# A change to a kernel

A Trainium2 kernel in raw Bass. Each change is traced through the code before it is run; then its result is given, and at the end why.

## The inputs

From the reference program:

~~~python
kernel_name = 'mk_gnn_preln_d1_gnn_r32_9c816e'
~~~

The reference program's inputs, by name, type and shape:

~~~text
x: float32 [3125, 128]
src: int32 [103125]
dst: int32 [103125]
edge_attr_16: float32 [103125, 16]
L0_gnn_W1: float32 [5, 256, 256]
L0_gnn_B1: float32 [5, 256]
L0_gnn_BNW: float32 [5, 256]
L0_gnn_BNB: float32 [5, 256]
L0_gnn_W2: float32 [5, 128, 256]
L0_gnn_B2: float32 [5, 128]
L0_gnn_EW: float32 [5, 128, 16]
L0_gnn_EB: float32 [5, 128]
~~~

## The kernel

This version passes the check below. Parts that the changes do not touch are left out, as marked.

~~~python
import concourse.bass as bass
from concourse import mybir
from contextlib import ExitStack
P = 128
N_NODES, D = 3125, 128
N_EDGES, EDGE_F = 103125, 16
HID = 2 * D
LAYERS = 5
EPS = 1e-5
NODE_TILES = -(-N_NODES // P)
LAST_ROWS = N_NODES - (NODE_TILES - 1) * P
REC = 1 + EDGE_F
GW = 3
SG = 6
SC = SG * GW
COLS = 25 * 7 * SC
STRIPS = COLS // SC
GROUPS = COLS // GW
CHUNKS = 7
CW = COLS // CHUNKS
CSTRIPS = CW // SC
WIN_G = P
WIN = 2 * P
STEP = 8
AW = NODE_TILES * GW
AP = AW + 1
SLOTS = 2
DST_SLOTS = 2
CNT_BANKS = 3
FIRSTS = -(-N_EDGES // WIN) - 1
LIN = (FIRSTS + 1) * WIN
PAIRS = LIN + WIN
FAR = 1 << 20
STRIPS0, GB = 10, 126
BLOCK0 = STRIPS0 * SG
BLOCKS = 1 + -(-(GROUPS - BLOCK0) // GB)
KEYG = BLOCK0 + (BLOCKS - 1) * GB
CHUNK_GROUPS = GROUPS // CHUNKS
OV = 2
KEYS = KEYG + OV * CHUNKS
ROW_TILES = 33
RUN = 11
TILES = ROW_TILES * NODE_TILES
STEPS = -(-(-(-N_EDGES // P)) // RUN)
DW = 40
LEAD = 6
ATTR_PARTS = ((0, 2), (2, 4), (4, 9), (9, 16), (16, 25))
DST_ROWS = (13, 12)
ORDER = -(-N_EDGES // P)
SELF_TILE = TILES
BATCH = 5
PAD_TILES = TILES + NODE_TILES
BATCHES = PAD_TILES // BATCH
UNITS = -(-NODE_TILES // 4)
UW = 4 * P
TERMS = 6
SK = TERMS * REC
PIECES = 2
# ... lines 59 to 64 stand in the diff
ACT = mybir.ActivationFunctionType
F32, BF16, FP16, I32 = mybir.dt.float32, mybir.dt.bfloat16, mybir.dt.float16, mybir.dt.int32
AX = mybir.AxisListType
W1A, W2T, B1, BNW, BNB, B2 = 0, 256, 512, 514, 516, 518
WP_COLS = 646
W1B, EWB = 0, 256
MP_COLS = 256 + SK
PLUS1, S_A, S_B, M_A, M_B, EPSC, ZERO, STACK = 0, 1, 2, 3, 4, 5, 6, 8
C_COLS = STACK + SK
ds = bass.ds
STAGE, DST_AT, TAB_AT, X_AT, ATTR_AT = 616, 1640, 1706, 1772, 2028
SUMS_AT, SQUARES_AT, SHIFT_AT, NORM_AT = 7, 20, 34, 36
PICK_AT, OV_KEYS_AT, CHECK_AT = 32, 45, 74
PAIR = 2
OV_AT = (56, 60, 74, 98, 124, 148, 170)
SPARE_ROWS, LO_AT = 6, 2250
AGG0_AT, AGG0_SPAN = 68, 106
class Steps:
    def __init__(self, engine, sem, base=0):
        self.engine, self.sem, self.base, self.n = engine, sem, base, 0
    def then(self, ins):
        self.n += 1
        ins.then_inc(self.sem, 1)
        self.engine.wait_ge(self.sem, self.base + self.n)
def in_block(b):
    return BLOCK0 if b == 0 else GB
def base_of(b):
    return 0 if b == 0 else BLOCK0 + (b - 1) * GB
def block_of(u):
    return 0 if u < STRIPS0 else 1 + (u - STRIPS0) // (GB // SG)
def starts_strip(b):
    return b + 6 if b >= 2 else -1
def keys_strip(b):
    return 2 * b + 14 if b >= 2 else 3
def strip_at(u):
    return u + sum(at <= u for at in OV_AT)
def batch_at(u):
    return u // PAIR + sum(at <= u for at in OV_AT)
def overflow_batch(c):
    return OV_AT[c] // PAIR + sum(at < OV_AT[c] for at in OV_AT)
def last_counted(n):
    for c in range(CHUNKS):
        if overflow_batch(c) == n:
            return overflow_at(c)
    return max(strip_at(u) for u in range(STRIPS) if batch_at(u) == n)
def overflow_at(c):
    return OV_AT[c] + sum(at < OV_AT[c] for at in OV_AT)
def window_of(i, q):
    return P * (i // 3) + 43 * (i % 3) + 4 * q - 17
def last_step(c):
    return max(i for i in range(STEPS) if window_of(i, 0) < (c + 1) * CW)
def step_strip(i):
    return max(i - LEAD, 0)
def ln_tiles(u, at):
    return range(2 * (u - at), min(2 * (u - at) + 2, NODE_TILES)) if at <= u else ()
def diag_pieces():
    pieces = []
    for k in range(NODE_TILES):
        a, end = k * P, min((k + 1) * P, COLS)
        while a < end:
            b = min(end, (a // CW + 1) * CW)
            pieces.append((k, a, b))
            a = b
    return pieces
def agg0_steps(u):
    n = CHUNKS * NODE_TILES - NODE_TILES
    return [(j // NODE_TILES, j % NODE_TILES) for j in range(n) if AGG0_AT + j * AGG0_SPAN // n == u]
def gin_program(nc, x, first, dst_lin, pair_lin, order, dst_win, src, dst, attr, consts, wpack, mpack, out, rest_dram, starts, picks):
    assert COLS % CHUNKS == 0 and CW % SC == 0 and CHUNKS % 2 == 1 and UNITS % 2 == 1
    assert SG * AW <= 512 and PAD_TILES % BATCH == 0 and TILES * P >= N_EDGES and STEPS * RUN <= TILES
    with ExitStack() as whole:
        def sem(name):
            return whole.enter_context(nc.semaphore(name))
        def sb(ctx, name, shape, dt):
            return ctx.enter_context(nc.sbuf_tensor(name, shape, dt))
        banks = [whole.enter_context(nc.psum_tensor(f"bank{i}", [P, 512], F32)) for i in range(8)]
        adj_t = sb(whole, "adj", [P, NODE_TILES * COLS], BF16)
        adj = adj_t[:, :].rearrange("p (k c) -> p k c", k=NODE_TILES)
        hp_t = sb(whole, "h_pieces", [P, NODE_TILES * PIECES * D], FP16)
        hp = hp_t[:, :].rearrange("p (k s f) -> p k s f", k=NODE_TILES, s=PIECES)
# ... lines 145 to 153 left out
        def half_of(s):
            return hp[UPPER * s:UPPER * s + LAST_ROWS, NODE_TILES - 1, 0, :]
# ... lines 156 to 159 left out
        def rest_view(c, w):
            return h1[:, 0, :].bitcast(BF16)[:, ds(c * (2 * LW), w)]
# ... lines 162 to 178 left out
        with ExitStack() as ctx:
# ... lines 180 to 184 left out
            iota_lo = sb(ctx, "iota_lo", [P, P], BF16)
# ... lines 186 to 211 left out
            a_oh = [carve(PAIR * SG * AP) for _ in range(SLOTS)]
            key_lo = carve(KEYS * 2).rearrange("p (g t) -> p g t", t=2)
            sums = agg0[0:REC, 0:CW]
            at = CW
            dst_oh = agg0[:, at:at + DST_SLOTS * RUN * DW].rearrange("p (b x) -> p b x", b=DST_SLOTS)
            at += DST_SLOTS * RUN * DW
            piece = agg0[0:SK, at:at + CW // 2].bitcast(BF16)
            at += CW // 2
            iota_d = agg0[:, at:at + DW]
            assert at + DW <= 4 * CW and LO_AT >= 5 * CW
# ... lines 222 to 233 left out
            ov_lo = adj[0:CHUNKS, SPARE_ROWS - 1, ATTR_AT:ATTR_AT + n_ov]
            ov_a = adj[0:CHUNKS, SPARE_ROWS - 1, ATTR_AT + n_ov:ATTR_AT + 2 * n_ov]
# ... lines 236 to 245 left out
            def lo_st(b):
                return adj[0:in_block(b), 2 * b + 1, STAGE + 4 * WIN_G:STAGE + 5 * WIN_G]
            def a_st(b):
                return adj[0:in_block(b), 2 * b + 1, STAGE + 5 * WIN_G:STAGE + 6 * WIN_G]
# ... lines 250 to 257 left out
            def squares(k):
                return adj[:, 21 + k // 8, STAGE + k % 8 * D:STAGE + (k % 8 + 1) * D]
# ... lines 260 to 279 left out
            s_iota = sem("iotas_made")
# ... lines 281 to 321 left out
            cnt_ps, att_ps, stack_ps, agg0_ps = banks[0:CNT_BANKS], banks[3:5], banks[5], banks[6:8]
            PIECES_OWN = diag_pieces()
            def out_view(u):
                return adj[:, :, ds(u * SC, SC)].rearrange("p k (g m) -> p k g m", g=SG)
# ... lines 326 to 332 left out
            def own_before(c):
                return sum(b <= (c + 1) * CW for _, _, b in PIECES_OWN)
            def agg0_products(k, c, bank, stop):
                for s in pieces_of(k):
                    last = nc.tensor.matmul(bank[:, 0:CW], hp[:, k, s, :], adj[:, k, ds(c * CW, CW)],
# ... lines 338 to 347 left out
            with nc.Block() as block:
                @block.sync
                def _(sp):
# ... lines 351 to 393 left out
                    for c in range(CHUNKS):
# ... lines 395 to 398 left out
                        sp.dma_start(adj[UPPER:UPPER + LAST_ROWS, NODE_TILES - 1, c * CW:(c + 1) * CW],
                                     adj[0:LAST_ROWS, NODE_TILES - 1, c * CW:(c + 1) * CW]).then_inc(s_copy, 16)
                    sp.wait_ge(s_copy, 16 * CHUNKS)
                @block.gpsimd
                def _(pool):
# ... lines 404 to 407 left out
                    nc.gpsimd.iota(thr[:, BLOCKS:BLOCKS + 1], [[0, 1]], base=0, channel_multiplier=CW,
# ... lines 409 to 415 left out
                    nc.gpsimd.iota(iota_lo[:, :], [[1, P]], base=0, channel_multiplier=0,
                                   allow_small_or_imprecise_dtypes=True)
                    nc.gpsimd.iota(iota_d, [[1, DW]], base=0, channel_multiplier=0,
                                   allow_small_or_imprecise_dtypes=True).then_inc(s_iota, 1)
# ... lines 420 to 438 left out
                    def low_piece(i):
                        pool.wait_ge(s_hi, i + 1)
                        nc.gpsimd.tensor_tensor(units(hp, i)[:, :, 1, :], units(x_st, i), units(hp, i)[:, :, 0, :],
                                                ALU.subtract).then_inc(hp_done, 1)
                    def add_own(n):
                        k, a, b = PIECES_OWN[n]
                        pool.wait_ge(s_ev, strip_at(-(-b // SC) - 1) + 1)
                        nc.gpsimd.tensor_tensor(adj[:, k, a:b], adj[:, k, a:b], ident[:, a - k * P:b - k * P],
                                                ALU.add).then_inc(s_own, 1)
                    def add_overflow(c):
                        if c == 0:
                            pool.wait_ge(s_pcol, 16)
                        cols = [pool.value_load(ov_col[0:1, n:n + 1], min_val=c * CW, max_val=(c + 1) * CW - GW)
# ... lines 452 to 456 left out
                        for i, col in enumerate(cols):
                            nc.gpsimd.tensor_tensor(adj[:, :, ds(col, GW)], adj[:, :, ds(col, GW)],
# ... lines 459 to 491 left out
                def _(dve):
# ... lines 493 to 551 left out
                    def one_hots(n, g, tiles):
                        if n >= SLOTS:
                            dve.wait_ge(s_cnt, last_counted(n - SLOTS) + 1)
                        equal(lo_oh[n % SLOTS][:, 0:tiles * P], iota_lo, key_lo[:, g:g + tiles], P, tiles)
# ... lines 556 to 571 left out
                    dve.wait_ge(s_iota, 1)
# ... lines 573 to 616 left out
                            dve.wait_ge(s_hi, UNITS)
                            V.tensor_tensor(half_of(1), x_st[0:LAST_ROWS, NODE_TILES - 1, :], half_of(0),
                                            ALU.subtract).then_inc(hp_done, 1)
                        if u == CHECK_AT:
                            dve.wait_ge(s_order, 32)
                            dve.wait_ge(s_step, STEPS)
                            steps.then(V.tensor_scalar(beyond, rel_d, 0.0, None, ALU.add, ALU.max, accum_out=off[:, :]))
                            steps.then(V.tensor_scalar(beyond, rel_d, 0.0, None, ALU.add, ALU.min, accum_out=at_least[:, 2:3]))
                        for h in range(2):
                            if u == CHECK_AT + 1 + h:
                                steps.then(V.tensor_tensor(moved, order_st(h)[:, 1:], order_st(h)[:, 0:ORDER // 2],
                                                           ALU.subtract))
                                steps.then(V.tensor_scalar(moved, moved, 0.0, None, ALU.add, ALU.min,
                                                           accum_out=at_least[:, h:h + 1]))
                        if u == CHECK_AT + 3:
                            steps.then(V.tensor_scalar(bad[:, 1:2], off[:, :], float(DW), None, ALU.is_ge))
                            steps.then(V.tensor_reduce(off[:, :], at_least[:, :], AX.X, ALU.min))
                            steps.then(V.tensor_scalar(bad[:, 0:1], off[:, :], 0.0, None, ALU.is_lt))
                            V.tensor_reduce(bad[:, 4:5], bad[:, 0:4], AX.X, ALU.add).then_inc(s_bad, 1)
                        if u == CHECK_AT + 8:
                            dve.wait_ge(s_all, 1)
                            V.tensor_scalar(flag[:, :], stack_ps[0:1, 0:1], 0.5, None, ALU.is_ge).then_inc(s_flag, 1)
                    dve.wait_ge(l_wp, 16)
                    w1 = wp[:, W1A:W1A + HID]
                    V.tensor_scalar(w1, w1, 1.0 / LN_SCALE, None, ALU.mult).then_inc(w1_scaled, 1)
                    dve.wait_ge(m_ps, 1)
                    edge_weight_pieces(V, steps, mt0, stack_ps)
                @block.tensor
                def _(pe):
                    def transpose_keys(bank, at, st, n):
                        return nc.tensor.matmul(bank[:, at:at + n], st, ident[0:n, 0:n], start=(at == 0), stop=True,
                                                skip_group_check=True)
                    def transposes(b):
                        pe.wait_ge(s_key, 2 * b + 2)
                        if b >= 2:
                            pe.wait_ge(s_kout, 2 * b - 2)
                        bank = agg0_ps[b % 2]
                        if b < BLOCKS:
                            transpose_keys(bank, 0, lo_st(b), in_block(b))
                            last = transpose_keys(bank, GB, a_st(b), in_block(b))
                        else:
                            for n, st in enumerate((ov_lo, ov_a)):
                                for i in range(OV):
                                    last = transpose_keys(bank, n * GB + i * CHUNKS, st[:, i * WIN_G:(i + 1) * WIN_G], CHUNKS)
                        last.then_inc(s_tr, 1)
                    def counts(n, batch, first, tiles):
                        pe.wait_ge(s_oh, batch + 1)
                        if n >= CNT_BANKS:
                            pe.wait_ge(s_ev, n - CNT_BANKS + 1)
                        lo = lo_oh[batch % SLOTS][:, first * P:(first + tiles) * P]
                        a = a_oh[batch % SLOTS][:, first * AP:(first + tiles) * AP]
                        for g in range(tiles):
                            last = nc.tensor.matmul(cnt_ps[n % CNT_BANKS][:, g * AW:(g + 1) * AW], lo[:, g * P:(g + 1) * P],
                                                    a[:, g * AP:g * AP + AW], start=(g == 0), stop=True,
                                                    skip_group_check=True)
                        last.then_inc(s_cnt, 1)
                    def attr_step(i):
                        pe.wait_ge(s_doh, i + 1)
                        k = i // 3
                        for m, (a, _) in enumerate(ATTR_PARTS):
                            if i == 3 * a:
                                pe.wait_ge(s_attr[m], 16)
                        for q in range(RUN):
                            t = (i % 3) * RUN + q
                            c0 = window_of(i, q)
                            for c in range(CHUNKS):
                                a, b = max(c0, c * CW), min(c0 + DW, (c + 1) * CW)
                                if a >= b:
                                    continue
                                opens = c not in begun
                                if opens:
                                    begun.add(c)
                                    if c >= 2:
                                        pe.wait_ge(s_sums, c - 1)
                                last = nc.tensor.matmul(att_ps[c % 2][0:REC, a - c * CW:b - c * CW],
                                                        attr_i[:, k, t * REC:(t + 1) * REC],
                                                        dst_oh[:, i % DST_SLOTS, q * DW + a - c0:q * DW + b - c0],
                                                        start=opens, stop=True, skip_group_check=True)
                        last.then_inc(s_step, 1)
                        for c in range(CHUNKS):
# ... lines 697 to 702 stand in the diff
                    for u in range(STRIPS):
                        for c in range(CHUNKS):
                            if u == OV_AT[c]:
                                counts(overflow_at(c), overflow_batch(c), 0, OV)
                        for b in range(1, BLOCKS):
                            if u == keys_strip(b) + 1:
                                transposes(b)
                        if u == OV_KEYS_AT + 1:
                            transposes(BLOCKS)
                        counts(strip_at(u), batch_at(u), u % PAIR * SG, SG)
                        if u + LEAD < STEPS:
                            attr_step(u + LEAD)
                        for c in range(CHUNKS):
                            if u == step_strip(last_step(c)) + 2:
                                pe.wait_ge(s_sums, c + 1)
                                if c >= 1:
                                    pe.wait_ge(s_s6, c)
                                stack(CW).then_inc(s_stk, 1)
                            if u == step_strip(last_step(c)) + 4:
                                pe.wait_ge(s_diag_m, 1)
                                pe.wait_ge(s_pc, 2 * c + 1)
                                take_off(diag_a, CW).then_inc(s_stk, 1)
                            if u == step_strip(last_step(c)) + 6:
                                pe.wait_ge(s_pc, 2 * c + 2)
                                take_off(diag_b, CW).then_inc(s_stk, 1)
                        if u == CHECK_AT + 6:
                            pe.wait_ge(s_bad, 1)
                            pe.wait_ge(s_s6, CHUNKS)
                            nc.tensor.matmul(stack_ps[0:1, 0:1], bad[:, 4:5], ones[:, :], start=True, stop=True,
                                             skip_group_check=True).then_inc(s_all, 1)
                        for c, k in agg0_steps(u):
                            if k == 0:
                                pe.wait_ge(s_own, own_before(c))
                                pe.wait_ge(s_ov, OV * (c + 1))
                                pe.wait_ge(hp_done, UNITS)
                                if c >= 2:
                                    pe.wait_ge(s_agg0_ev, c - 1)
                            if k == NODE_TILES - 1:
                                pe.wait_ge(s_copy, 16 * (c + 1))
                            last = agg0_products(k, c, agg0_ps[c % 2], k == NODE_TILES - 1)
                            if k == NODE_TILES - 1:
                                last.then_inc(s_agg0, 1)
                    c = CHUNKS - 1
                    pe.wait_ge(l_mp, 16)
                    pe.wait_ge(s_flag, 1)
                    edge_weight_product(pe, stack_ps).then_inc(m_ps, 1)
                    pe.wait_ge(s_own, len(PIECES_OWN))
                    pe.wait_ge(s_ov, OV * CHUNKS)
                    pe.wait_ge(s_agg0_ev, c - 1)
                    for k in range(NODE_TILES):
                        if k == NODE_TILES - 1:
# ... lines 754 to 759 stand in the diff
                        act.wait_ge(s_tr, b + 1)
                        for n, out in enumerate((key_lo, key_a)):
                            if b < BLOCKS:
                                src_ps = agg0_ps[b % 2][:, n * GB:n * GB + in_block(b)]
                                nc.scalar.activation(out[:, base_of(b):base_of(b) + in_block(b)],
                                                     src_ps.unsqueeze(2).to_broadcast([P, in_block(b), 2]),
                                                     ACT.Copy).then_inc(s_kout, 1)
                            else:
                                src_ps = agg0_ps[b % 2][:, n * GB:n * GB + OV * CHUNKS].rearrange("p (i c) -> p c i", i=OV)
                                nc.scalar.activation(out[:, KEYG:KEYG + OV * CHUNKS].rearrange("p (c i) t -> p c i t", i=OV),
                                                     src_ps.unsqueeze(3).to_broadcast([P, CHUNKS, OV, 2]),
                                                     ACT.Copy).then_inc(s_kout, 1)
                    def normalise(k):
                        nc.scalar.activation(x_st[:, k, :], x_st[:, k, :], ACT.Relu, bias=ln_shift[:, k:k + 1],
                                             scale=ln_rstd[:, k:k + 1]).then_inc(s_y, 1)
                    def high_piece(i):
                        act.wait_ge(s_y, min(4 * i + 4, NODE_TILES))
                        nc.scalar.activation(units(hp, i)[:, :, 0, :], units(x_st, i), ACT.Copy).then_inc(s_hi, 1)
                    def chunk_out(c):
                        act.wait_ge(s_agg0, c + 1)
                        if c == 5:
                            act.wait_ge(s_cnt, strip_at(STRIPS - 1) + 1)
                        nc.scalar.activation(agg0[:, c * CW:(c + 1) * CW], agg0_ps[c % 2][:, 0:CW],
                                             ACT.Copy).then_inc(s_agg0_ev, 1)
                    keys_out(0)
                    for u in range(STRIPS):
                        for c in range(CHUNKS):
                            if u == OV_AT[c]:
                                n = overflow_at(c)
                                act.wait_ge(s_cnt, n + 1)
                                if c >= 1:
                                    act.wait_ge(s_ov, OV * c)
                                nc.scalar.activation(ov_st, cnt_ps[n % CNT_BANKS][:, 0:OV * AW],
                                                     ACT.Copy).then_inc(s_ev, 1)
                        n = strip_at(u)
                        act.wait_ge(s_cnt, n + 1)
                        nc.scalar.activation(out_view(u), bank_view(n % CNT_BANKS), ACT.Copy).then_inc(s_ev, 1)
                        for b in range(1, BLOCKS):
                            if u == keys_strip(b) + 1:
                                keys_out(b)
                        if u == OV_KEYS_AT + 1:
                            keys_out(BLOCKS)
                        for c in range(CHUNKS):
                            at = u - step_strip(last_step(c))
                            if at == 1:
                                act.wait_ge(s_att, c + 1)
                                if c >= 1:
                                    act.wait_ge(s_stk, 3 * c - 2)
                                nc.scalar.activation(sums, att_ps[c % 2][0:REC, 0:CW], ACT.Copy).then_inc(s_sums, 1)
                            if at == 3:
                                if c == 0:
                                    act.wait_ge(l_c, 16)
                                act.wait_ge(s_stk, 3 * c + 1)
                                stacked_out(piece, CW).then_inc(s_pc, 1)
                            if at == 5:
                                act.wait_ge(s_stk, 3 * c + 2)
                                stacked_out(piece, CW).then_inc(s_pc, 1)
                            if at == 7:
                                act.wait_ge(s_stk, 3 * c + 3)
                                stacked_out(s6[:, c * CW:(c + 1) * CW], CW).then_inc(s_s6, 1)
                        for k in ln_tiles(u, SUMS_AT):
                            if k == 0:
                                act.wait_ge(s_x, 32)
                            nc.scalar.activation(x_st[:, k, :], x_st[:, k, :], ACT.Copy, accum_out=ln_sum[:, k:k + 1]
                                                 ).then_inc(s_sum, 1)
                            if k == NODE_TILES - 1:
                                act.wait_ge(s_sum, NODE_TILES)
                                nc.scalar.activation(ln_minus, ln_sum, ACT.Copy, scale=-1.0 / D).then_inc(s_minus, 1)
                        for k in ln_tiles(u, SQUARES_AT):
                            if k == 0:
                                act.wait_ge(s_minus, 1)
                            nc.scalar.activation(squares(k), x_st[:, k, :], ACT.Square, bias=ln_minus[:, k:k + 1],
                                                 accum_out=ln_sq[:, k:k + 1]).then_inc(s_mv, 1)
                            if k == NODE_TILES - 1:
                                act.wait_ge(s_mv, NODE_TILES)
                                nc.scalar.activation(ln_sd, ln_sq, ACT.Sqrt, bias=cst[:, EPSC:EPSC + 1], scale=1.0 / D
                                                     ).then_inc(s_sd, 1)
                        k = u - NORM_AT
                        if 0 <= k < NODE_TILES:
                            if k == 0:
# ... lines 840 to 858 left out
            g_src, g_d, g_hi = (carve(BATCH, I32) for _ in range(3))
            g_rel, g_clip = (carve(SG * BATCH, F32).rearrange("p (g j) -> p g j", g=SG) for _ in range(2))
# ... lines 861 to 882 left out
            with nc.If(general > 0):
                with nc.Block() as block:
                    @block.sync
                    def _(sp):
# ... lines 887 to 903 left out
                        sp.dma_start(adj[UPPER:UPPER + LAST_ROWS, NODE_TILES - 1, :],
                                     adj[0:LAST_ROWS, NODE_TILES - 1, :]).then_inc(s_gcopy, 16)
                        sp.wait_ge(s_gcopy, 32)
                        with sp.Fori(0, CHUNKS) as c:
                            with sp.Fori(0, NODE_TILES) as k:
                                sp.wait_ge(s_gfree, c * NODE_TILES + k + 1)
                                sp.dma_start(rest_view(0, CW), rest_dram[:, ds(k * COLS + c * CW, CW)]).then_inc(s_gload, 16)
                    @block.gpsimd
                    def _(pool):
# ... lines 913 to 917 left out
                    def _(dve):
                        V = nc.vector
                        dve.wait_ge(s_gset, 1)
                        with dve.Fori(0, STRIPS) as u:
                            with dve.Fori(0, BATCHES) as t:
# ... lines 923 to 935 left out
                                equal(g_lo, iota_lo, g_klo, P, BATCH)
# ... lines 937 to 953 left out
                    def _(pe):
                        def batch(u, t, first_batch):
# ... lines 956 to 962 left out
                            for j in range(BATCH):
                                last = nc.tensor.matmul(att_ps[0][0:REC, 0:SC], g_attr[:, j * REC:(j + 1) * REC],
# ... lines 965 to 981 left out
                        with pe.Fori(0, CHUNKS) as c:
                            for k in range(NODE_TILES):
                                agg0_products(k, c, agg0_ps[0], False)
                            for k in range(NODE_TILES):
                                pe.wait_ge(s_gload, (c * NODE_TILES + k + 1) * 16)
                                for s in pieces_of(k):
                                    last = nc.tensor.matmul(agg0_ps[0][:, 0:CW], hp[:, k, s, :], rest_view(0, CW), start=False,
# ... lines 989 to 994 left out
                    def _(act):
                        with act.Fori(0, STRIPS) as u:
                            act.wait_ge(s_gcnt, (u + 1) * BATCHES)
                            nc.scalar.activation(out_view(u), bank_view(0), ACT.Copy)
                            nc.scalar.activation(sums[:, 0:SC], att_ps[0][0:REC, 0:SC], ACT.Copy).then_inc(s_gev, 1)
# ... lines 1000 to 1005 left out
                        with act.Fori(0, CHUNKS) as c:
                            act.wait_ge(s_gagg, c + 1)
                            nc.scalar.activation(agg0[:, ds(c * CW, CW)], agg0_ps[0][:, 0:CW], ACT.Copy).then_inc(s_gagg_ev, 1)
        with ExitStack() as ctx:
            aggT = sb(ctx, "aggT", [P, LW], F32)
# ... lines 1011 to 1016 left out
            small = sb(ctx, "bn_small", [P, 22], F32)
            mv = small[:, 0:4].rearrange("p (h s) -> p h s", h=2)
            ab = small[:, 4:8]
            mean_b, sd, rstd, scale, shift, ms, ub = (small[:, a:a + 2] for a in range(8, 22, 2))
            x_res = hp_t[:, 0:2 * NODE_TILES * D].bitcast(F32).rearrange("p (k f) -> p k f", k=NODE_TILES)
            agg_ps, w2_ps = banks[0:2], banks[2:4]
            w1_ps = [banks[4:6], banks[6:8]]
            l_x = sem("residual_loaded")
            rest_loaded = sem("count_rest_loaded")
            rest_free = sem("count_rest_buffer_free")
            ones_done = sem("ones_made")
            w_chain = sem("weights_chain")
            uw_done = sem("bound_parts_done")
            bound = sem("bound_summed")
            w2_scaled = sem("w2_scaled")
            agg_done = sem("agg_done")
            agg_ev = sem("agg_evacuated")
            w1_done = sem("w1_done")
            h1_ev = sem("h1_evacuated")
            st_done = sem("bn_stats_done")
            st_last = sem("bn_stats_complete")
            mv_done = sem("bn_moments_done")
            sd_done = sem("bn_deviation_done")
            relu0_done = sem("first_unit_second_half_done")
            bn_c = sem("bn_chain")
            bn_ready = sem("bn_ready")
            relu_done = sem("relu_done")
            w2_done = sem("w2_done")
            t_done = sem("bias_added")
            hi_done = sem("high_piece_done")
            o_done = sem("out_added")
            o_st = sem("out_stored")
            BN_STEPS = 4
            WSTEPS, M_STEPS = 16, 4
            def tiles_of(u):
                return 1 if u == UNITS - 1 else 4
            def rows_of(u):
                return LAST_ROWS if u == UNITS - 1 else P
            def unit_view(half, u):
                k, r = tiles_of(u), rows_of(u)
                if u == UNITS - 1:
                    return aggT[0:r, half * D:(half + 1) * D].rearrange("p (k f) -> p k f", k=k)
                return h1[0:r, half, u * UW:u * UW + k * P].rearrange("p (k f) -> p k f", k=k)
            def w2_view(u):
                k, r = tiles_of(u), rows_of(u)
                return w2_ps[u % 2][0:r, 0:k * P].rearrange("p (k f) -> p k f", k=k)
            def hp_view(u, piece):
                k, r = tiles_of(u), rows_of(u)
                return hp[0:r, u * 4:u * 4 + k, piece, :]
            def sums_of(c):
                return aggT[:, 0:WIDTHS[c]] if c < CHUNKS - 1 else row[:, 0, 0:WIDTHS[c]]
            def later(l):
                return not (isinstance(l, int) and l == 0)
            with nc.Block() as block:
                @block.sync
                def _(sp):
                    def load_layer(l):
                        sp.wait_ge(hp_done, (l + 1) * UNITS)
                        sp.dma_start(mp, mpack[ds(l, 1)].rearrange("a p c -> (a p) c")).then_inc(l_mp, 16)
                        sp.dma_start(wp[:, :], wpack[ds(l, 1)].rearrange("a p c -> (a p) c")).then_inc(l_wp, 16)
                        with sp.If(general > 0):
                            for c, w in enumerate(WIDTHS):
                                with sp.Fori(0, NODE_TILES) as k:
                                    sp.wait_ge(rest_free, ((l - 1) * CHUNKS + c) * NODE_TILES + k + 1)
                                    sp.dma_start(rest_view(c, w), rest_dram[:, ds(k * COLS + c * LW, w)]
                                                 ).then_inc(rest_loaded, 16)
                    with sp.Fori(1, LAYERS) as l:
                        load_layer(l)
                    sp.wait_ge(agg_done, (LAYERS - 1) * CHUNKS)
                    sp.dma_start(x_res[:, 0:NODE_TILES - 1, :],
                                 x[0:(NODE_TILES - 1) * P, :].rearrange("(k p) f -> p k f", p=P)).then_inc(l_x, 16)
                    sp.dma_start(x_res[0:LAST_ROWS, NODE_TILES - 1, :],
                                 x[(NODE_TILES - 1) * P:N_NODES, :]).then_inc(l_x, 16)
                    for u in range(UNITS):
                        sp.wait_ge(o_done, u + 1)
                        if u < UNITS - 1:
                            sp.dma_start(out[u * UW:(u + 1) * UW, :].rearrange("(k p) f -> p k f", p=P),
                                         unit_view(1, u)).then_inc(o_st, 16)
                        else:
                            sp.dma_start(out[u * UW:N_NODES, :], aggT[0:LAST_ROWS, D:2 * D]).then_inc(o_st, 16)
# ... lines 1097 to 1102 stand in the diff
                            pe.wait_ge(agg_ev, n - 1)
                        def products(k, stop):
                            for s in pieces_of(k):
                                last = nc.tensor.matmul(agg_ps[b][:, 0:w], hp[:, k, s, :], adj[:, k, c * LW:c * LW + w],
                                                        start=(k == 0 and s == 0), stop=stop and s == pieces_of(k)[-1])
                            return last
                        for k in range(NODE_TILES - 1):
                            if c == 0 and k % 4 == 0:
                                pe.wait_ge(hp_done, l * UNITS + k // 4 + 1)
                            products(k, False)
                        if c == 0:
                            pe.wait_ge(hp_done, (l + 1) * UNITS)
                        with pe.If(general > 0):
                            for k in range(NODE_TILES):
                                pe.wait_ge(rest_loaded, (n * NODE_TILES + k + 1) * 16)
                                for s in pieces_of(k):
                                    last = nc.tensor.matmul(agg_ps[b][:, 0:w], hp[:, k, s, :], rest_view(c, w),
                                                            start=False, stop=False)
                                last.then_inc(rest_free, 1)
                            products(NODE_TILES - 1, True).then_inc(agg_done, 1)
                        with pe.Else():
                            products(NODE_TILES - 1, True).then_inc(agg_done, 1)
                    def hidden(l, c, b):
                        w = WIDTHS[c]
                        if c == 0:
                            pe.wait_ge(m_done, l + 1)
                            pe.wait_ge(w1_scaled, l + 1)
                        if c >= 2:
                            pe.wait_ge(h1_ev, l * CHUNKS + c - 1)
                        for h in range(2):
                            nc.tensor.matmul(w1_ps[b][h][:, 0:w], m6[:, h * P:(h + 1) * P], s6[:, c * LW:c * LW + w],
                                             start=True, stop=False)
                        if later(l):
                            pe.wait_ge(agg_ev, (l - 1) * CHUNKS + c + 1)
                        sums_in = sums_of(c) if later(l) else agg0[:, c * LW:c * LW + w]
                        for h in range(2):
                            nc.tensor.matmul(w1_ps[b][h][:, 0:w], wp[:, W1A + h * P:W1A + (h + 1) * P], sums_in,
                                             start=False, stop=True).then_inc(w1_done, 1)
                    def edge_weights(l):
                        pe.wait_ge(l_mp, (l + 1) * 16)
                        edge_weight_product(pe, w2_ps[0]).then_inc(m_ps, 1)
                    def bounds(l):
                        pe.wait_ge(uw_done, l + 1)
                        for h in range(2):
                            last = nc.tensor.matmul(w2_ps[1][:, 0:D], ones[:, :], uw[:, h * P:(h + 1) * P],
                                                    start=(h == 0), stop=(h == 1))
                        last.then_inc(bound, 1)
                    def project(l, u, final):
                        if u == 0 and not final:
                            pe.wait_ge(w2_scaled, l + 1)
                        pe.wait_ge(relu_done, l * UNITS + u + 1)
                        if u == 0:
                            pe.wait_ge(relu0_done, l + 1)
                        if u >= 2:
                            pe.wait_ge(t_done, l * UNITS + u - 1)
                        r = rows_of(u)
                        for j in range(tiles_of(u)):
                            for h in range(2):
                                a = u * UW + j * P
                                last = nc.tensor.matmul(w2_ps[u % 2][0:r, j * P:(j + 1) * P], h1[:, h, a:a + r],
                                                        wp[:, W2T + h * P:W2T + (h + 1) * P], start=(h == 0), stop=(h == 1))
                        last.then_inc(w2_done, 1)
                    def layer(l, final):
                        aggregate(l, 0, 0)
                        edge_weights(l)
                        aggregate(l, 1, 1)
                        hidden(l, 0, 0)
                        aggregate(l, 2, 0)
                        hidden(l, 1, 1)
                        if not final:
                            bounds(l)
                        for c in range(3, CHUNKS):
# ... lines 1175 to 1188 stand in the diff
                        layer(l, False)
                    layer(LAYERS - 1, True)
                @block.scalar
                def _(act):
                    def evac_agg(l, c, b, final):
                        n = (l - 1) * CHUNKS + c
                        act.wait_ge(agg_done, n + 1)
                        if 1 <= c < CHUNKS - 1:
                            act.wait_ge(w1_done, (l * CHUNKS + c) * 2)
                        if c == CHUNKS - 1 and not final:
                            act.wait_ge(w2_scaled, l + 1)
                        nc.scalar.activation(sums_of(c), agg_ps[b][:, 0:WIDTHS[c]], ACT.Copy).then_inc(agg_ev, 1)
                    def evac_h1(l, c, b):
                        for h in range(2):
                            if c == CHUNKS - 1 and h == 1:
                                act.wait_ge(st_last, l + 1)
                            else:
                                act.wait_ge(st_done, l * (2 * CHUNKS - 1) + 2 * c + h + 1)
                            last = nc.scalar.activation(h1[:, h, c * LW:c * LW + WIDTHS[c]], w1_ps[b][h][:, 0:WIDTHS[c]], ACT.Identity,
                                                        bias=wp[:, B1 + h:B1 + h + 1])
                        last.then_inc(h1_ev, 1)
                    def relu(l, u):
                        for h in range(1 if u == 0 else 2):
                            v = h1[:, h, u * UW:min((u + 1) * UW, N_NODES)]
                            last = nc.scalar.activation(v, v, ACT.Relu, bias=shift[:, h:h + 1], scale=scale[:, h:h + 1])
                        last.then_inc(relu_done, 1)
                    def normalise(l, final):
                        act.wait_ge(mv_done, l + 1)
                        nc.scalar.activation(sd[:, :], mv[:, :, 1], ACT.Sqrt, bias=cst[:, EPSC:EPSC + 1]).then_inc(sd_done, 1)
                        act.wait_ge(bn_ready, l + 1)
                        for u in range(UNITS + 2):
                            if u < UNITS:
                                relu(l, u)
                            if u >= 2 and not final:
                                act.wait_ge(t_done, l * UNITS + u - 1)
                                nc.scalar.activation(hp_view(u - 2, 0), unit_view(0, u - 2), ACT.Relu).then_inc(hi_done, 1)
                    def layer(l, final):
                        act.wait_ge(l_wp, (l + 1) * 16)
                        evac_agg(l, 0, 0, final)
                        for c in range(1, CHUNKS):
                            evac_agg(l, c, c % 2, final)
                            evac_h1(l, c - 1, (c - 1) % 2)
                        evac_h1(l, CHUNKS - 1, 0)
                        normalise(l, final)
                    for c in range(CHUNKS):
                        evac_h1(0, c, c % 2)
                    normalise(0, False)
                    for l in range(1, LAYERS - 1):
                        layer(l, False)
                    layer(LAYERS - 1, True)
                @block.gpsimd
                def _(pool):
                    nc.gpsimd.memset(ones[:, :], 1.0).then_inc(ones_done, 1)
                @block.vector
                def _(dve):
                    V = nc.vector
                    def absolute(out, v):
                        return V.scalar_tensor_tensor(out, v, -1.0, v, ALU.mult, ALU.max)
                    def weights(l, final):
                        steps = Steps(dve, w_chain, l * WSTEPS)
                        dve.wait_ge(l_wp, (l + 1) * 16)
                        w1 = wp[:, W1A:W1A + HID]
                        w2 = wp[:, W2T:W2T + HID].rearrange("p (h f) -> p h f", h=2)
                        if later(l):
                            V.tensor_scalar(w1, w1, inv[:, 0:1], None, ALU.mult).then_inc(w1_scaled, 1)
                            dve.wait_ge(m_ps, l + 1)
                            edge_weight_pieces(V, steps, mt, w2_ps[0])
                        else:
                            dve.sem_inc(w_chain, M_STEPS)
                            steps.n = M_STEPS
                        if final:
                            return steps
                        steps.then(absolute(ab, wp[:, BNW:BNB + 2]))
                        steps.then(V.scalar_tensor_tensor(ub, ab[:, 0:2], float(N_NODES) ** 0.5, ab[:, 2:4], ALU.mult,
                                                          ALU.add))
                        parts = uw[:, :].rearrange("p (h f) -> p h f", h=2)
                        steps.then(absolute(parts, w2))
                        V.tensor_tensor(parts, parts, ub.unsqueeze(2).to_broadcast([P, 2, D]), ALU.mult).then_inc(uw_done, 1)
                        return steps
                    def scale_of_bound(l, steps):
# ... lines 1269 to 1412 left out
~~~

## The check

Each version is built for the chip and then run in the instruction-level simulator with its race detector on. The run must end, and the outputs must be finite and agree with the reference within bounds. A version can fail by a data race, a semaphore race, a deadlock, NaN or inf, wrong values, a read of memory that it has not written, or a refusal by the build. The simulator fills memory that was never written with NaN and refuses most reads of bytes that still belong to an earlier tile.

## Change 1, to the kernel above

~~~diff
--- before.py
+++ after.py
@@ -59,6 +59,7 @@
 UPPER = 64
 LW = 504
 WIDTHS = [min(LW, N_NODES - c * LW) for c in range(CHUNKS)]
+WARM_START, WARM_TAIL, WARM_FLAG, WARM_NORM = 45, 4, 4, 15
 LN_SCALE = 1024.0
 TOP = 2.0 ** 14
 ALU = mybir.AluOpType
@@ -697,6 +698,9 @@
                             if i == last_step(c):
                                 pe.sem_inc(s_att, 1)
                     begun = set()
+                    pe.wait_ge(s_iota, 1)
+                    for n in range(WARM_START):
+                        nc.tensor.matmul(agg0_ps[1][:, 0:P], iota_lo[:, :], iota_lo[:, :], start=True, stop=True)
                     for i in range(LEAD):
                         attr_step(i)
                     transposes(0)
@@ -754,6 +758,8 @@
                             pe.wait_ge(s_copy, 16 * CHUNKS)
                         last = agg0_products(k, c, agg0_ps[c % 2], k == NODE_TILES - 1)
                     last.then_inc(s_agg0, 1)
+                    for n in range(WARM_TAIL):
+                        nc.tensor.matmul(att_ps[1][:, 0:CW], adj[:, 0, 0:P], adj[:, 0, 0:CW], start=True, stop=True)
                 @block.scalar
                 def _(act):
                     def keys_out(b):
@@ -1097,6 +1103,9 @@
                     sp.wait_ge(o_st, 16 * UNITS)
                 @block.tensor
                 def _(pe):
+                    def keep_busy(n):
+                        for _ in range(n):
+                            nc.tensor.matmul(agg_ps[1][:, 0:LW], adj[:, 0, 0:P], adj[:, 0, 0:LW], start=True, stop=True)
                     def aggregate(l, c, b):
                         n, w = (l - 1) * CHUNKS + c, WIDTHS[c]
                         if c >= 2:
@@ -1175,14 +1184,17 @@
                             aggregate(l, c, c % 2)
                             hidden(l, c - 1, (c - 1) % 2)
                         hidden(l, CHUNKS - 1, 0)
+                        keep_busy(WARM_NORM)
                         for u in range(UNITS):
                             project(l, u, final)
                     pe.wait_ge(ones_done, 1)
                     pe.sem_inc(rest_free, 1)
+                    keep_busy(WARM_FLAG)
                     for c in range(CHUNKS):
                         hidden(0, c, c % 2)
                         if c == 1:
                             bounds(0)
+                    keep_busy(WARM_NORM)
                     for u in range(UNITS):
                         project(0, u, False)
                     for l in range(1, LAYERS - 1):
~~~

### Trace

1. The hunks in order:
- Constants: WARM_START 45, WARM_TAIL 4, WARM_FLAG 4, WARM_NORM 15.
- PE start, phase 1: a wait on `s_iota`, then 45 matmuls from `iota_lo` into `agg0_ps[1][:, 0:P]`, bank 7.
- PE end, phase 1: 4 matmuls from `adj[:, 0, 0:P]` and `adj[:, 0, 0:CW]` (CW = 3150/7 = 450) into `att_ps[1]`, bank 4.
- Phase 2: `keep_busy` writes `agg_ps[1][:, 0:LW]`, bank 1, LW = 504, from `adj[:, 0, ...]`.
- Phase 2 calls: 15 after `hidden(l, CHUNKS - 1, 0)` in each layer, 4 after `pe.sem_inc(rest_free, 1)`, 15 before the layer 0 projections.

No semaphore is incremented by any addition.

2. Legality. Every operand is bf16 in SBUF on 128 partitions, with stationary width 128. Outputs of 128, 450 and 504 fp32 fit one 512-word bank. `iota_lo` and `s_iota` are in phase 1 scope; `agg_ps` is defined before the second Block. The loop variable `n` shadows nothing, since `counts` takes its own `n`. Legal.

3. Who writes `iota_lo` before the first read? Pool issues `nc.gpsimd.iota(iota_lo...)`, then `iota(iota_d...)` with `.then_inc(s_iota, 1)`. Only the second signals. Is the first complete by then? The Trainium skill's GPSIMD page says a core starts instruction N+1 after finishing its share of N, and N+1 completes only when all eight cores have. Value 1 therefore covers `iota_lo`. The values 0..127 give a product of at most 128·127·127, which is finite.

4. Can the new `pe.wait_ge(s_iota, 1)` hang? The first PE work is `attr_step(0)`, waiting on `s_doh` from DVE, which itself does `dve.wait_ge(s_iota, 1)`. Pool lines 404 to 415 are partly left out; no printed line makes Pool wait for PE before the iotas. The increment is single and monotone, so no semaphore ambiguity appears.

5. Bank 7 afterwards. The first other user is `transposes(1)` (b % 2 = 1); `transposes(0)` and ACT's `keys_out(0)` use bank 6. Do stale written-bits in columns 0..127 spoil the transpose at column GB = 126, which has start=False? `transpose_keys(bank, 0, ...)` has `start=(at == 0)`, and the PSUM page says such a matmul clears the bits of the whole bank over the quadrants written. Columns 126 and 127 are then overwritten. ACT reads bank 7 only after `s_tr` reaches 2. Matmuls complete in program order, so the last warm matmul is done by then.

6. Bank 4 at the tail. ACT reads `att_ps[c % 2]` with c = 1, 3, 5. PE has passed `pe.wait_ge(s_sums, c + 1)` up to 7 for c = 6, so the c = 5 read is over. DVE at that time uses `stack_ps` (bank 5), and ACT's `chunk_out(6)` reads bank 6. The next printed user of bank 4 is `hidden`'s `w1_ps[0][0]` with `start=True`. No conflict.

7. `adj[:, 0, 0:450]` at the tail. ACT's `out_view` writes and Pool's additions come first. PE waited for `s_own` = all pieces and `s_ov` = OV·CHUNKS, and chunk 0's product already read exactly these columns. The `s_copy` DMAs touch only k = NODE_TILES - 1. Finite counts.

8. `keep_busy(WARM_FLAG)`. Bank 1 was `cnt_ps[1]`. Has ACT finished evacuating it? `add_own` waits for `s_ev` of the strip ending its piece, the last piece ending at the final strip; PE waited for all `s_own`. Closed. In the general branch ACT reads `bank_view(0)` only, and `agg0_products` there reads `adj` on PE beforehand. Some of that branch is left out. Columns 450..503 were read earlier by chunk 1's product, so they are written.

9. `keep_busy(WARM_NORM)` in layer l. First trip, layer 0: no aggregation exists, so bank 1 is idle. Layers 1, 2, 3 and 4: ACT's odd reads end with `evac_agg(l, 5, 1)`. `hidden(l, 5, 1)` waits `agg_ev` at (l-1)·7+6, and `hidden(l, 6, 0)` at (l-1)·7+7. For l = 1 that is 6 and 7; for l = 4, 27 and 28. Both precede the warm matmuls, so ACT has left bank 1.

10. Does the junk reach a sum? `aggregate(l + 1, 1, 1)` opens with `start=(k == 0 and s == 0)`, clearing and overwriting. Its group closes with stop=True in either branch, so `keep_busy` never lands inside an open group. Between them PE writes only banks 2 to 7 and bank 0.

11. Is `adj` overwritten late? In the last layer SP loads `x_res`, which lies in `hp_t`, and the output goes through `h1` and `aggT`. No printed line writes `adj` in phase 2. DVE lines 1269 to 1412 are left out.

12. Forecast: no fault found on the printed lines. The riskiest access is `keep_busy`'s write of bank 1 against ACT's evacuation of chunk 5; it is closed by `pe.wait_ge(agg_ev, (l - 1) * CHUNKS + c + 1)` in `hidden`. The version should pass.

Verdict before the run: it passes the check (chance of passing: 94 in 100).

### Result

The version passed the check. It also gave the right result on a Trainium2 chip.

## Why change 1 passed

A near version failed with a data race:

~~~text
RaceCondition: Single-core race (core 0)
READ(h_pieces) without proper synchronization with prior op WRITE(h_pieces) that updates residual_loaded to 16, but this READ only waited on residual_loaded >= 0. The prior op is SDMA packets on HWDGE queue of SP (qSPDynamicHW) engines 0,1,2,3,4,5,6,7,8,9,10,11,12,13,14,15 (#42 on engine 0).
[cut]
~~~

From that version to this one:

~~~diff
--- before.py
+++ after.py
@@ -760,5 +760,5 @@
                     last.then_inc(s_agg0, 1)
                     for n in range(WARM_TAIL):
-                        nc.tensor.matmul(att_ps[1][:, 0:CW], hp[:, 0, 0, :], adj[:, 0, 0:CW], start=True, stop=True)
+                        nc.tensor.matmul(att_ps[1][:, 0:CW], adj[:, 0, 0:P], adj[:, 0, 0:CW], start=True, stop=True)
                 @block.scalar
                 def _(act):
@@ -1106,5 +1106,5 @@
                     def keep_busy(n):
                         for _ in range(n):
-                            nc.tensor.matmul(agg_ps[1][:, 0:LW], hp[:, 0, 0, :], adj[:, 0, 0:LW], start=True, stop=True)
+                            nc.tensor.matmul(agg_ps[1][:, 0:LW], adj[:, 0, 0:P], adj[:, 0, 0:LW], start=True, stop=True)
                     def aggregate(l, c, b):
                         n, w = (l - 1) * CHUNKS + c, WIDTHS[c]
~~~

The easiest place to break was the operand choice in `keep_busy`, called by `layer(LAYERS - 1, True)`. SP waits `sp.wait_ge(agg_done, (LAYERS - 1) * CHUNKS)`, which is 4·7 = 28, reached by the last `aggregate`. It then loads `x_res`, a view of `hp_t[:, 0:2 * NODE_TILES * D]`, the same bytes as `hp`. `agg_done` covers the aggregation's reads of `hp` and nothing PE issues later. `keep_busy(WARM_NORM)` comes after `hidden(l, CHUNKS - 1, 0)`, hence after that increment.

The near version read `hp[:, 0, 0, :]` there. Its first `x_res` DMA, covering `x_res[:, 0:NODE_TILES - 1, :]`, writes those bytes and raises `residual_loaded`. The message names exactly that: a READ of `h_pieces` that waited only for `residual_loaded >= 0` against an SP DMA WRITE setting it to 16. The message does not name the reading instruction, but among the reads in which the two versions differ, only those of `keep_busy` in the last layer come after the final `agg_done` increment.

This version reads `adj[:, 0, 0:P]` and `adj[:, 0, 0:LW]`, which no printed line writes in that phase. The output bank is safe too: `pe.wait_ge(agg_ev, (l - 1) * CHUNKS + c + 1)` puts ACT's last bank 1 read before the warm matmuls. The deciding rule, that a read needs a wait against a DMA write of the same bytes, comes from the message.

The trace in hindsight. Step 11 decided it: it sets `x_res` in `hp_t` and finds no printed write to `adj`. It did not note that SP may load `x_res` while `keep_busy` runs; step 12 ranked the bank 1 write as riskiest, whereas the near version broke on the read operand.

Step 8 is false in "ACT reads `bank_view(0)` only": the printed general branch also reads `att_ps[0]` and `agg0_ps[0]`, banks 3 and 6; neither is bank 1. Step 2 miscounts in "before the second Block": the second printed `nc.Block()` is the general branch's and precedes `agg_ps`, which is defined before the third, where `keep_busy` stands, so its verdict holds.

Steps 8 and 11 rest partly on left-out lines (part of the general branch, the later vector code), and step 4 on unprinted Pool lines. The pass settles these for the branches and inputs that ran; whether the general branch ran is not shown.

To carry over. When filler matmuls are added to keep TensorE busy, check their read operands as well as their output bank: a buffer reloaded by a DMA that waits only for the last real use is unsafe to read afterwards without a wait for that DMA, while one that nothing rewrites is safe once its writes have been waited for.
